# A change to a kernel

A Trainium2 kernel in raw Bass. Each change is traced through the code before it is run; then its result is given, and at the end why.

## The inputs

The reference program's inputs, by name, type and shape:

~~~text
x: float32 [8, 96, 64, 64]
L0_conv_in_proj_w: float32 [384, 96]
L0_conv_conv_w: float32 [192, 1, 4]
L0_conv_conv_b: float32 [192]
L0_conv_x_proj_w: float32 [38, 192]
L0_conv_dt_proj_w: float32 [192, 6]
L0_conv_dt_proj_b: float32 [192]
L0_conv_A_log: float32 [192, 16]
L0_conv_D: float32 [192]
L0_conv_out_proj_w: float32 [96, 192]
L0_conv_ln_gamma: float32 [96]
L0_conv_ln_beta: float32 [96]
L1_attn_Wqkv: float32 [96, 288]
L1_attn_bqkv: float32 [288]
L1_attn_Wff: float32 [96, 96]
L1_attn_bff: float32 [96]
L1_ffn_W1: float32 [384, 96]
L1_ffn_b1: float32 [384]
L1_ffn_W2: float32 [96, 384]
L1_ffn_b2: float32 [96]
~~~

## The kernel

This version passes the check below. Parts that the changes do not touch are left out, as marked.

~~~python
import numpy as np
import concourse.bass as bass
from concourse import mybir
from contextlib import ExitStack
B, C, L = 8, 96, 4096
INNER, STATE, TAPS, RANK = 192, 16, 4, 6
HEADS, HIDDEN = 6, 384
T = 512
CH = L // T
HALO = TAPS - 1
S = T + 1
LOW = 128
HIGH = INNER - LOW
NSUB = 4
QUADS = 6
QUAD = 4
BLOCKS = QUADS * QUAD
LEAD = 2
ROW = C * L // 128
GT = ROW // CH
FIRST = 3
ZS = 3
XS = 3
LINEAR = 40.0
H = T // 2
W2 = T + H
SPIN = 256
AHEAD = 2
# ... lines 29 to 34 stand in the diff
NDA = 2
FEED_PE = [("apply", 0), ("up1", 4), ("down", 5), ("var", 2), ("up0", 3), ("up2", 3), ("cen", 1)]
FEED_ACT = [("hc1", 4), ("yc", 5), ("ln", 2), ("rs", 2), ("hc0", 3), ("sq", 1), ("hc2", 3)]
FEED_DVE = [("q8", 3), ("x2", 0), ("hb0", 4), ("hb2", 4), ("hb1", 4), ("h8", 4), ("yb", 5)]
OVER = 1
def build(nc, I, cols, out):
    f32, f16 = mybir.dt.float32, mybir.dt.float16
    fp8 = mybir.dt.float8e5
    ALU = mybir.AluOpType
# ... lines 44 to 46 left out
    with ctx:
# ... lines 48 to 51 left out
        def sem(name):
            return ctx.enter_context(nc.semaphore(name))
        LAST = B * CH - 1
# ... lines 55 to 65 left out
        def place(k):
            return (k if known(k) else k.c) % CH
        def there(k):
            return not known(k) or 0 <= k <= LAST
        def early(k):
            return not known(k) or 0 <= k <= LAST - CH
        def leading(k):
            return 0 < k < CH + 1
        def inside(k):
# ... lines 75 to 80 stand in the diff
            return k * per + more if known(k) else k.first[per] + (k.c * per + more)
        def kept(k):
            return count(k, 16, 16 * (CH + 2) + 16)
        class Progress:
            def __init__(self, name, per=1, exists=there):
                self.sem, self.per, self.exists = sem(name), per, exists
            def at(self, k, n=None):
                return count(k, self.per, LEAD * self.per + (self.per if n is None else n))
        class ByBatch(Progress):
            def at(self, k, n=None):
                return batch(k) * self.per + (LEAD * self.per + (self.per if n is None else n))
        class Ahead(Progress):
            def at(self, k):
                return count(k, 1, LEAD + 1 - FIRST * CH)
        R = sb("R", [128, QUADS, QUAD, S])
        flat = R[:, :, :, :].rearrange("p s q t -> p (s q t)")
        gx = [flat[:, n * ROW:(n + 1) * ROW].rearrange("p (k t) -> p k t", t=T) for n in range(FIRST)]
        stage = flat[:, FIRST * ROW:QUADS * QUAD * S]
# ... lines 99 to 113 left out
        wz, cb, dsk, wx, one_row, dtw = (W[n] for n in ("wz_in", "conv_b", "D", "wx", "one_row", "dtw"))
# ... lines 115 to 142 left out
        Bs = sb("Bs", [128, 2, 2, T])
# ... lines 144 to 147 left out
        us = sb("us", [128, QUADS, T])
        D = sb("D", [128, NDBU, QUAD, T + 1])[:, :, :, 0:T]
        bc_d = nc.dram_tensor("bc_d", (2, 2, STATE, T), f32).ap()
        lo_d = nc.dram_tensor("lo_d", (2, 2, 32, QUAD, T), f32).ap()
# ... lines 152 to 176 left out
        Y, PB, G0, G1, G2, G3 = bank("Y"), bank("PB"), bank("G0"), bank("G1"), bank("G2"), bank("G3")
# ... lines 178 to 180 left out
        gx_in = [sem("gx_in0"), sem("gx_in1"), sem("gx_in2"), sem("gx_in3")]
        g_stats = sem("g_stats")
        s_in = sem("s_in")
        passed = sem("passed")
        x_in, xq_in = sem("x_in"), sem("xq_in")
        bc_out, sp_out = sem("bc_out"), [sem("dl_out"), sem("du_out")]
        b_in = [sem("b_in0"), sem("b_in1")]
        c_in = [sem("c_in0"), sem("c_in1")]
# ... lines 189 to 194 stand in the diff
        x1_in, th_in = sem("x1_in"), sem("th_in")
        late_x, late_t = sem("late_x"), sem("late_t")
        normed = Progress("normed")
        gset = ByBatch("gset")
        gn_mean, gn_dev = Ahead("gn_mean"), Ahead("gn_dev")
        gn_aggr, gn_mm, gn_act = ByBatch("gn_aggr"), ByBatch("gn_mm", 2), ByBatch("gn_act", 6, later)
        front_mm = Progress("front_mm", 4)
        front_ev = Progress("front_ev", 4)
        silued = Progress("silued", 2)
        back_mm = Progress("back_mm", 3)
        st_done = Progress("st_done")
        sp_done = Progress("sp_done", 3)
        dl_done, du_done = Progress("dl_done"), Progress("du_done")
        exp_done = Progress("exp_done", BLOCKS)
        b_put = Progress("b_put", 3)
        dbu_d, dbu_p = Progress("dbu_d", 3), Progress("dbu_p", 3)
        scanned = Progress("scanned", BLOCKS)
        hc_done = Progress("hc_done", QUADS)
        summed = Progress("summed", QUADS)
        skipped = Progress("skipped")
        gated = Progress("gated", 2)
        post_mm = Progress("post_mm", 6)
        post_act = Progress("post_act", 5)
        post_ln = Progress("post_ln", 2)
        post_dve = Progress("post_dve", 4)
        fold_mm, fold_ev = ByBatch("fold_mm", 4), ByBatch("fold_ev", 4, early)
        f_apply, last_tokens = sem("f_apply"), sem("last_tokens")
        f_x2, f_cen, f_sq, f_var = (Progress(n, 1, inside) for n in ("f_x2", "f_cen", "f_sq", "f_var"))
        f_ln, f_rs, f_q8 = (Progress(n, 1, inside) for n in ("f_ln", "f_rs", "f_q8"))
        f_up, f_h16, f_hb, f_h8 = (
            Progress("f_up", 3, inside), Progress("f_h16", 3, inside), Progress("f_hb", 3, inside),
            Progress("f_h8", 1, inside))
        f_down, f_y16, f_yb, f_out = (Progress(n, 1, inside) for n in ("f_down", "f_y16", "f_yb", "f_out"))
        by_act = [normed, gset, gn_mean, gn_dev, gn_act, front_ev, silued, st_done, sp_done, b_put, exp_done, post_act,
                  post_ln, f_sq, f_ln, f_rs, f_h16, f_hb, f_h8, f_y16, f_yb]
        by_dve = [gn_aggr, dl_done, dbu_d, scanned, gated, post_dve, f_q8, f_out, fold_ev]
        by_pe = [gn_mm, front_mm, back_mm, summed, skipped, post_mm, fold_mm, f_x2, f_cen, f_var, f_up, f_down]
        by_pool = [du_done, dbu_p, hc_done]
        def credit(eng, sems):
            for s in sems:
                eng.sem_inc(s.sem, LEAD * s.per)
        block = ctx.enter_context(nc.Block())
        def own_wait(eng):
            eng.sem_inc(passed, 1)
        EXP_LN, SILU = "natural_log_exp_and_others", "silu_and_others"
        PERS = (1, 2, 3, 4, 5, 6, 16, BLOCKS, 32)
        def iterations(eng, iteration, begin=-AHEAD, end=LAST + 1 + ON):
            for g in range(begin, end):
                iteration(g)
        def freed(progress, k, n=None):
            if not progress.exists(k):
# ... lines 246 to 251 stand in the diff
            for s in range(len(ks) + max(lag for _, lag in order)):
                for name, lag in order:
                    if 0 <= s - lag < len(ks):
                        steps[name](ks[s - lag])
        LEFT = list(range(LAST + 1 - CH - OVER, LAST + 1))
        LATE_CEN, LATE_VAR, LATE_UP, LATE_APPLY, LATE_DOWN = (G0, G1), G2, (DA[0], DA[1], Y), PB, G3
        def x1_of(m):
            if known(m) and m == LAST:
                return x1[:, :]
            return xt[:, m % XS, :] if early(m) else tx[:, place(m), :]
        def tokens_of(m):
            if known(m) and m == LAST:
# ... lines 264 to 269 left out
        def low(buf, s):
            return buf[:, 0:QUAD, :]
        def high(buf):
            return buf[:, QUAD:QUADS, :].unsqueeze(1).to_broadcast([128, 2, 2, T])
        def shaped(quad, s):
            return quad if s in LOWS else quad.rearrange("p (w i) t -> p w i t", i=2)
        def of_states(buf, s):
            if s in LOWS:
                h, w = LOWS[s]
                return buf[:, h, w, :].unsqueeze(1).to_broadcast([128, QUAD, T])
            return buf[:, HIGHS[s], :, :].unsqueeze(2).to_broadcast([128, 2, 2, T])
# ... lines 281 to 283 left out
        def _(sp_eng):
# ... lines 285 to 307 left out
            def load_stats(k):
                sp_eng.wait_ge(gn_dev.sem, gn_dev.at(k - 1))
# ... lines 310 to 312 left out
            def keep_x1(k):
                if not known(k) or k < LAST:
                    sp_eng.wait_ge(post_dve.sem, post_dve.at(k, 2))
# ... lines 316 to 318 left out
            def keep_th(k):
                if not known(k) or k < LAST:
                    sp_eng.wait_ge(post_dve.sem, post_dve.at(k, 3))
# ... lines 322 to 324 left out
            def spill_bc(k):
                sp_eng.wait_ge(st_done.sem, st_done.at(k))
                if there(k - 2):
                    for n in range(2):
                        sp_eng.wait_ge(b_in[n], count(k - 2, 16, 16))
                        sp_eng.wait_ge(c_in[n], count(k - 2, 16, 16))
# ... lines 331 to 336 left out
            def spill(k, w):
                done, src, spread_in = ((dl_done, dl, d_in), (du_done, du, u_in))[w]
                p = place(k) % 2
                sp_eng.wait_ge(done.sem, done.at(k))
                if there(k - 2):
                    for n in range(2):
                        sp_eng.wait_ge(spread_in[n], count(k - 2, 16, 16))
                sp_eng.dma_start(lo_d[p, w].rearrange("e i t -> (e i) t"), src[:, part(0)]).then_inc(sp_out[w], 16)
                spill_high(p, w, src)
            def first_spills():
# ... lines 347 to 349 left out
                for w, done, src in ((0, dl_done, dl), (1, du_done, du)):
                    sp_eng.wait_ge(done.sem, done.at(0))
                    sp_eng.sem_inc(sp_out[w], 16)
                    spill_high(0, w, src)
            def copies(src, n):
                return src.rearrange("e i t -> e (i t)").unsqueeze(1).to_broadcast([32, NSUB, n * T])
            def spread(k, w, n, dst, landed):
# ... lines 357 to 359 left out
                else:
                    sp_eng.wait_ge(sp_out[w], count(k, 48, 48))
                if n == 0:
                    sp_eng.dma_start(dst[:, 0:QUAD, :], copies(lo_d[p, w], QUAD)).then_inc(landed[0], 16)
                else:
                    sp_eng.dma_start(dst[:, QUAD:QUADS, :], copies(hi_d[p, w], 2)).then_inc(landed[1], 16)
            def spread_delta(k, n):
                sp_eng.wait_ge(exp_done.sem, exp_done.at(k - 1, (4, 6)[n] * QUAD))
                spread(k, 0, n, ds, d_in)
            def spread_du(k, n):
                if n == 0:
                    sp_eng.wait_ge(dbu_d.sem, dbu_d.at(k - 1))
                sp_eng.wait_ge(dbu_p.sem, dbu_p.at(k - 1, 1 + 2 * n))
                spread(k, 1, n, us, u_in)
# ... lines 374 to 376 left out
            def load_b(k, n):
                sp_eng.wait_ge(bc_out, count(k, 16, 16))
                sp_eng.wait_ge(dbu_d.sem, dbu_d.at(k - 1, 2 + n))
                sp_eng.wait_ge(dbu_p.sem, dbu_p.at(k - 1, 2 + n))
                sp_eng.dma_start(Bs[:, n, :, :].rearrange("p w t -> p (w t)"),
                                 states(place(k) % 2, 0, n)).then_inc(b_in[n], 16)
            def load_c(k, n):
                sp_eng.wait_ge(bc_out, count(k, 16, 16))
# ... lines 385 to 400 left out
            def store(m):
                sp_eng.wait_ge(f_out.sem, f_out.at(m))
# ... lines 403 to 405 left out
            def load_late():
                sp_eng.wait_ge(summed.sem, summed.at(LAST))
                sp_eng.wait_ge(x1_out, kept(LAST - 1))
                sp_eng.wait_ge(th_out, kept(LAST - 1))
# ... lines 410 to 413 left out
            def iteration(g):
# ... lines 415 to 461 left out
                if known(g) and g == LAST + 1:
                    load_late()
            iterations(sp_eng, iteration)
            for m in LEFT[OVER:]:
                sp_eng.wait_ge(f_out.sem, f_out.at(m))
                t = place(m) * T
                sp_eng.dma_start(out[batch(m), :, t:t + T], x1_of(m)).then_inc(o_out, 16)
            sp_eng.wait_ge(o_out, kept(LAST))
        @block.gpsimd
        def _(pool):
            credit(nc.gpsimd, by_pool)
            def first_delta_u():
                pool.wait_ge(dl_low, 1)
                pool.wait_ge(silued.sem, silued.at(0, 1))
                nc.gpsimd.tensor_tensor(du[:, part(0)], dl[:, part(0)], u[:, 0, part(0)], ALU.mult).then_inc(du_low, 1)
                pool.wait_ge(dl_done.sem, dl_done.at(0))
                nc.gpsimd.tensor_tensor(du[:, part(1)], dl[:, part(1)], u[:, 0, part(1)], ALU.mult).then_inc(du_done.sem, 1)
            def delta_u(k):
# ... lines 480 to 482 left out
                    pool.wait_ge(low_out[1], 16)
                pool.wait_ge(dl_done.sem, dl_done.at(k))
                pool.wait_ge(silued.sem, silued.at(k, 1))
                if there(k - 1):
                    pool.wait_ge(sp_out[1], count(k - 1, 48, 48))
                nc.gpsimd.tensor_tensor(du[:, :], dl[:, :], u[:, place(k) % 2, :], ALU.mult)\
                    .then_inc(du_done.sem, 1)
            def inputs(k, s, done=dbu_p.sem):
# ... lines 491 to 496 stand in the diff
                pool.wait_ge(scanned.sem, scanned.at(k, QUAD * (s + 1)))
                pool.wait_ge(c_in[pair(s)], count(k, 16, 16))
                nc.gpsimd.tensor_tensor(shaped(R[:, s, :, 0:T], s), shaped(R[:, s, :, 1:S], s), of_states(Cs, s),
                                        ALU.mult).then_inc(hc_done.sem, 1)
            def iteration(g):
                if there(g - 1):
                    product(g - 1, 5)
                if there(g):
# ... lines 505 to 518 left out
            def late_result(m):
                pool.wait_ge(f_yb.sem, f_yb.at(m))
                pool.wait_ge(f_x2.sem, f_x2.at(m))
                nc.gpsimd.tensor_tensor(x1_of(m), y16[:, :], x1_of(m), ALU.add).then_inc(f_out.sem, 1)
# ... lines 523 to 525 left out
        def _(act):
            credit(nc.scalar, by_act)
# ... lines 528 to 534 left out
            def chunk_mean(k):
                act.wait_ge(s_in, count(k, 16, 16 - 16 * FIRST * CH))
                if place(k) == 0:
                    act.wait_ge(gn_aggr.sem, gn_aggr.at(k - CH))
                i, j = place(k) // 2, 3 * (place(k) % 2)
                nc.scalar.activation(xg[:, :], xg[:, :], ACT.Identity, scale=1.0 / GT,
                                     accum_out=bsa[:, i, j + 1:j + 2]).then_inc(gn_mean.sem, 1)
            def chunk_dev(k):
                act.wait_ge(gn_mean.sem, gn_mean.at(k))
                i, j = place(k) // 2, 3 * (place(k) % 2)
                nc.scalar.activation(xg[:, :], xg[:, :], ACT.Square, scale=-1.0 * GT, bias=bsa[:, i, j + 1:j + 2],
                                     accum_out=bsa[:, i, j + 2:j + 3]).then_inc(gn_dev.sem, 1)
            def group_square(k, src, n):
                if n == 1:
                    act.wait_ge(gn_mm.sem, gn_mm.at(k, 1))
                    nc.scalar.activation(gt[:, 0:1], src[:, 0:1], ACT.Square).then_inc(gn_act.sem, 1)
                else:
                    act.wait_ge(gn_act.sem, gn_act.at(k, 1))
                    nc.scalar.activation(gt[:, 1:2], gt[:, 0:1], ACT.Identity,
                                         bias=mv[:, batch(k) % FIRST, 1:2]).then_inc(gn_act.sem, 1)
                    nc.scalar.activation(gt[0:C, 2:3], src[0:C, 1:2], ACT.Identity,
                                         scale=-1.0).then_inc(gn_act.sem, 1)
            def group_scale(k, src, n):
                if n == 1:
                    act.wait_ge(gn_mm.sem, gn_mm.at(k, 2))
                    nc.scalar.activation(gt[0:C, 3:4], src[0:C, 0:1], ACT.Ln,
                                         bias=epsn[0:C, :]).then_inc(gn_act.sem, 1)
                elif n == 2:
                    act.wait_ge(gn_act.sem, gn_act.at(k, 4))
                    nc.scalar.activation(gsc[:, :], gt[0:C, 3:4], ACT.Exp, scale=-0.5).then_inc(gn_act.sem, 1)
                else:
                    act.wait_ge(gn_act.sem, gn_act.at(k, 5))
                    nc.scalar.activation(gsh[:, :], gt[0:C, 2:3], ACT.Identity,
                                         scale=gsc[:, :]).then_inc(gn_act.sem, 1)
            for n in range(1, 3):
                group_square(0, G0, n)
            for n in range(1, 4):
                group_scale(0, G1, n)
            def set_batch(k):
                act.wait_ge(gn_act.sem, gn_act.at(k))
                nc.scalar.copy(cgs[:, 0:1], gsc[:, :])
                nc.scalar.copy(cgs[:, 1:2], gsh[:, :]).then_inc(gset.sem, 1)
                act.wait_ge(gset.sem, gset.at(k))
            def norm(k):
                if place(k) == 0:
                    set_batch(k)
                act.wait_ge(x_in, count(k, 16, 16))
                lo = HALO if place(k) == 0 else 0
                if lo:
                    act.wait_ge(front_mm.sem, front_mm.at(k - 1))
                    nc.scalar.copy(un[:, 0:HALO], zero[0:C, 0:HALO])
                nc.scalar.activation(un[:, lo:], un[:, lo:], ACT.Identity, bias=cgs[:, 1:2],
                                     scale=cgs[:, 0:1]).then_inc(normed.sem, 1)
            def front_evac(k, n, src):
                evac(k, n, src, n + 1)
            def evac(k, n, src, after):
                act.wait_ge(front_mm.sem, front_mm.at(k, after))
                if n == 0:
                    act.wait_ge(silued.sem, silued.at(k - 1, 1 if k == 1 else None))
                if n in (0, 3):
                    v = n // 3
                    nc.scalar.activation(raw[:, 0, part(v)], src[:, 0:T - H * v], ACT.Identity,
                                         bias=cb[:, v:v + 1]).then_inc(front_ev.sem, 1)
                else:
                    v = n - 1
                    nc.scalar.copy(raw[:, 1, part(v)], src[:, 0:T - H * v]).then_inc(front_ev.sem, 1)
            def silu_u(k, after=None):
                act.wait_ge(front_ev.sem, front_ev.at(k, after))
                act.wait_ge(skipped.sem, skipped.at(k - 2))
                act.wait_ge(du_done.sem, du_done.at(k - 2))
                nc.scalar.activation(u[:, place(k) % 2, :], raw[:, 0, :], ACT.Silu).then_inc(silued.sem, 1)
            def silu(k):
                silu_u(k)
                if there(k - ZS):
                    act.wait_ge(gated.sem, gated.at(k - ZS))
                nc.scalar.activation(z[:, k % ZS, :], raw[:, 1, :], ACT.Silu).then_inc(silued.sem, 1)
                nc.scalar.preload_act_table_set(EXP_LN)
            def state_rows(k, src):
                act.wait_ge(back_mm.sem, back_mm.at(k, 1))
                act.wait_ge(back_mm.sem, back_mm.at(k - 1))
                if there(k - 1):
                    act.wait_ge(bc_out, count(k - 1, 16, 16))
                nc.scalar.activation(st[:, :], src[:, :], ACT.Identity, bias=one_row).then_inc(st_done.sem, 1)
            def parts(k, v, src):
                act.wait_ge(back_mm.sem, back_mm.at(k, 2 + v))
                act.wait_ge(du_done.sem, du_done.at(k - 1))
                if there(k - 1):
                    act.wait_ge(sp_out[0], count(k - 1, 48, 48))
                if k == 1:
                    act.wait_ge(low_out[0], 16)
                nc.scalar.activation(dl[:, part(v)], src[:, 0:T - H * v], ACT.Exp).then_inc(sp_done.sem, 1)
            def softplus(k):
                act.wait_ge(sp_done.sem, sp_done.at(k, 2))
                nc.scalar.activation(dl[:, :], dl[:, :], ACT.Ln, bias=1.0).then_inc(sp_done.sem, 1)
            def put_b(k, s):
                if k == 0 and s == 1:
                    return
                h, w = LOWS[s]
# ... lines 633 to 640 stand in the diff
                    act.wait_ge(d_in[0 if s in LOWS else 1], count(k, 16, 16))
                act.wait_ge(scanned.sem, scanned.at(k, j + 1 - NDA))
                i = q if s in LOWS else QUAD + q % 2
                nc.scalar.activation(DA[j % NDA][:, :], ds[:, i, :], ACT.Exp,
                                     scale=A[:, j:j + 1]).then_inc(exp_done.sem, 1)
            def square(k, n, src):
                act.wait_ge(post_mm.sem, post_mm.at(k, 1 + 2 * n))
                act.wait_ge(post_mm.sem, post_mm.at(k, 2) if n else post_mm.at(k - 1, 4))
                nc.scalar.activation(sq[:, :], src[0:C, :], ACT.Square).then_inc(post_act.sem, 1)
            def inv_ln(k, n, src):
                act.wait_ge(post_mm.sem, post_mm.at(k, 2 + 2 * n))
                act.wait_ge(post_dve.sem, post_dve.at(k, 1) if n else post_dve.at(k - 1, 3))
                nc.scalar.activation(rs[:, :], src[0:C, :], ACT.Ln, bias=epsn[0:C, :]).then_inc(post_ln.sem, 1)
            def inv_std(k, n):
                act.wait_ge(post_ln.sem, post_ln.at(k, n + 1))
                nc.scalar.activation(rs[:, :], rs[:, :], ACT.Exp, scale=-0.5).then_inc(post_act.sem, 1)
            def token_copy(k, src):
                act.wait_ge(post_mm.sem, post_mm.at(k, 5))
                act.wait_ge(post_mm.sem, post_mm.at(k - 1, 6))
                nc.scalar.copy(tT[:, :, 0:C], src[:, 0:4 * C].rearrange("p (a c) -> p a c", c=C))\
                    .then_inc(post_act.sem, 1)
# ... lines 662 to 665 left out
            def inv_ln_x2(m, src):
                act.wait_ge(f_var.sem, f_var.at(m))
                act.wait_ge(f_q8.sem, f_q8.at(m - 1))
# ... lines 669 to 672 left out
            def hidden(m, n, src):
                act.wait_ge(f_up.sem, f_up.at(m, n + 1))
                act.wait_ge(f_h8.sem, f_h8.at(m - 1))
                nc.scalar.copy(h16[:, n, :], src[:, :]).then_inc(f_h16.sem, 1)
# ... lines 677 to 684 left out
                nc.scalar.activation(h8[:, :, :], h16[:, :, :], ACT.Relu, saturate=False).then_inc(f_h8.sem, 1)
            def output(m, src):
                act.wait_ge(f_down.sem, f_down.at(m))
                act.wait_ge(f_out.sem, f_out.at(m - 1))
                nc.scalar.copy(y16[:, :], src[0:C, :]).then_inc(f_y16.sem, 1)
            def output_bias(m):
                act.wait_ge(f_y16.sem, f_y16.at(m))
                nc.scalar.activation(y16[:, :], y16[:, :], ACT.Identity, bias=b2q[:, :]).then_inc(f_yb.sem, 1)
# ... lines 693 to 708 stand in the diff
                    group_square(g + 3, PB, 1)
                    group_square(g + 3, PB, 2)
                decay(g, 1, 3)
# ... lines 712 to 719 stand in the diff
                    group_scale(g + 3, PB, 3)
                put_b(g, 3)
                decay(g, 2, 2)
                square(g - 1, 0, G1)
                decay(g, 2, 3)
                norm(g + 2)
                inv_ln(g - 1, 0, G3)
                inv_std(g - 1, 0)
# ... lines 728 to 736 left out
                front_evac(g + 2, 0, G3)
                decay(g, 4, 1)
                front_evac(g + 2, 1, G1)
# ... lines 740 to 742 left out
                front_evac(g + 2, 2, G3)
# ... lines 744 to 750 left out
            def iteration(g):
                if leading(g):
# ... lines 753 to 756 left out
                if there(g + 1) and g > 0:
                    front_evac(g + 1, 3, G1)
# ... lines 759 to 772 left out
                if place(g + 3) == 0 and later(g + 3):
                    group_square(g + 3, PB, 1)
                if there(g):
                    decay(g, 1, 2)
                if place(g + 3) == 0 and later(g + 3):
                    group_square(g + 3, PB, 2)
                if there(g):
                    decay(g, 1, 3)
                if inside(g - 11):
                    output(g - 11, G1)
# ... lines 783 to 791 left out
                if place(g + 3) == 0 and later(g + 3):
                    group_scale(g + 3, PB, 1)
                if there(g):
                    decay(g, 2, 2)
                if there(g - 1):
                    square(g - 1, 0, G1)
# ... lines 798 to 807 left out
                if place(g + 3) == 0 and later(g + 3):
                    group_scale(g + 3, PB, 2)
# ... lines 810 to 813 left out
                if place(g + 3) == 0 and later(g + 3):
                    group_scale(g + 3, PB, 3)
# ... lines 816 to 823 left out
                if there(g + 2):
                    front_evac(g + 2, 0, G3)
# ... lines 826 to 832 left out
                if there(g + 2):
                    front_evac(g + 2, 1, G1)
# ... lines 835 to 838 left out
                if there(g + 2):
                    front_evac(g + 2, 2, G3)
# ... lines 841 to 870 left out
            def ending():
                k, m = LAST, LEFT[0] - 1
# ... lines 873 to 875 left out
                output(m - 1, G1)
# ... lines 877 to 882 left out
                inv_ln(k, 1, G1)
# ... lines 884 to 894 left out
            def beginning():
                nc.scalar.copy(un[:, 0:HALO], zero[0:C, 0:HALO])
                act.wait_ge(x_in, 16)
                act.wait_ge(gn_act.sem, gn_act.at(0))
                nc.scalar.activation(un[:, HALO:], un[:, HALO:], ACT.Identity, bias=gsh[:, :],
                                     scale=gsc[:, :]).then_inc(normed.sem, 1)
                nc.scalar.preload_act_table_set(SILU)
                set_batch(0)
                for v, src in enumerate((G3, G1)):
                    act.wait_ge(front_mm.sem, front_mm.at(0, 1 + v))
                    last = nc.scalar.activation(u[:, 0, part(v)], src[:, 0:T - H * v], ACT.Silu, bias=cb[:, v:v + 1])
                    if v == 0:
                        last.then_inc(front_ev.sem, 2)
                    else:
                        last.then_inc(silued.sem, 1)
# ... lines 910 to 912 left out
                for v in range(2):
                    act.wait_ge(front_mm.sem, front_mm.at(0, 3 + v))
                    nc.scalar.copy(z[:, 0, part(v)], DA[v][:, 0:T - H * v]).then_inc(front_ev.sem, 1)
                norm(1)
                parts(0, 0, G3)
                act.wait_ge(sp_done.sem, sp_done.at(0, 1))
                nc.scalar.activation(dl[:, part(0)], dl[:, part(0)], ACT.Ln, bias=1.0).then_inc(soft_low, 1)
                parts(0, 1, G0)
                act.wait_ge(sp_done.sem, sp_done.at(0, 2))
                nc.scalar.activation(dl[:, part(1)], dl[:, part(1)], ACT.Ln, bias=1.0).then_inc(sp_done.sem, 1)
# ... lines 923 to 926 left out
                act.wait_ge(front_ev.sem, front_ev.at(0))
                nc.scalar.activation(z[:, 0, :], z[:, 0, :], ACT.Silu).then_inc(silued.sem, 1)
                evac(1, 3, G1, 4)
# ... lines 930 to 934 left out
            iterations(act, iteration, 0, LAST + 1)
# ... lines 936 to 941 left out
        def _(dve):
# ... lines 943 to 947 left out
            def stats(n, parts):
                per = ROW // T // len(parts)
                if n:
                    dve.wait_ge(gn_aggr.sem, gn_aggr.at(CH * n - CH))
# ... lines 952 to 957 left out
                nc.vector.bn_aggr(mv[:, n, :], bst[:, :, :]).then_inc(gn_aggr.sem, 1)
# ... lines 959 to 964 left out
            credit(nc.vector, by_dve)
# ... lines 966 to 968 left out
            for t in range(TAPS):
                step(nc.vector.tensor_tensor(wcv[:, t, :], wxm, cwb[:, t, :], ALU.mult))
# ... lines 971 to 973 left out
            for v in range(2):
                step(nc.vector.tensor_scalar(wd[:, v, :], wd[:, v, :], dsk[:, v:v + 1], None, ALU.mult))
            step(nc.vector.tensor_scalar(wom[:, :], wom[:, :], 1.0 / C, None, ALU.mult))
            for v in range(3):
                step(nc.vector.tensor_scalar(wo[:, v, :], wo[:, v, :], wom[:, v:v + 1], None, ALU.subtract))
            step(nc.vector.tensor_scalar(w1q[:, :], w1f, 1.0, None, ALU.mult, saturate=False))
            step(nc.vector.tensor_scalar(w2q[:, :, :], w2f, 1.0, None, ALU.mult, saturate=False))
            step(nc.vector.tensor_scalar(b1h[:, :], b1f, 1.0, None, ALU.mult, saturate=False))
            step(nc.vector.tensor_scalar(b2h[:, :], b2f, 1.0, None, ALU.mult, saturate=False))
# ... lines 983 to 986 left out
            wf = PB[0:C + 1, 0:2 * C].rearrange("p (v c) -> p v c", c=C)
# ... lines 988 to 990 left out
            def aggregate(k):
                if known(k) and k < FIRST * CH:
                    return
                dve.wait_ge(gn_dev.sem, gn_dev.at(k + CH - 1))
                dve.wait_ge(gn_act.sem, gn_act.at(k - CH))
                own_wait(nc.vector)
                nc.vector.bn_aggr(mv[:, batch(k) % FIRST, :], bsa[:, :, :]).then_inc(gn_aggr.sem, 1)
            def inputs(k, s):
                dve.wait_ge(scanned.sem, scanned.at(k, QUAD * (s + 1 - NDBU)))
                if k == 0 and s == 1:
                    return
                dve.wait_ge(b_put.sem, b_put.at(k, BY_DVE[s]))
                dve.wait_ge(u_in[0], count(k, 16, 16))
# ... lines 1004 to 1009 stand in the diff
                if q == 0:
                    if k == 0 and s == 1:
                        dve.wait_ge(first_quad, 1)
                    elif s in BY_DVE:
                        dve.wait_ge(dbu_d.sem, dbu_d.at(k, BY_DVE[s]))
# ... lines 1015 to 1020 stand in the diff
            def delta(k, *src):
                for v in range(2):
                    if v or k:
                        dve.wait_ge(sp_done.sem, sp_done.at(k))
                    else:
                        dve.wait_ge(soft_low, 1)
                    last = nc.vector.scalar_tensor_tensor(out=dl[:, part(v)], in0=dl[:, part(v)],
                                                          scalar=LINEAR, in1=src[v][:, 0:T - H * v], op0=ALU.min, op1=ALU.max)
                    if k == 0 and v == 0:
                        last.then_inc(dl_low, 1)
                last.then_inc(dl_done.sem, 1)
                if known(k) and k == 0:
                    stats(2, gx_in[3:4])
            def gate(k, v):
                dve.wait_ge(summed.sem, summed.at(k, 4 + 2 * v))
                dve.wait_ge(post_mm.sem, post_mm.at(k - 1, 1))
                nc.vector.tensor_tensor(yv[:, part(v)], Y[:, 0:T - H * v], z[:, k % ZS, part(v)], ALU.mult).then_inc(gated.sem, 1)
            def scale_out(k, o):
                dve.wait_ge(post_act.sem, post_act.at(k, 2))
                nc.vector.scalar_tensor_tensor(out=o[0:C, :], in0=o[0:C, :], scalar=gam, in1=rs[:, :],
                                               op0=ALU.mult, op1=ALU.mult).then_inc(post_dve.sem, 1)
            def add_x(k, o):
                dve.wait_ge(post_dve.sem, post_dve.at(k, 1))
                dve.wait_ge(xq_in, count(k, 16, 16))
                nc.vector.scalar_tensor_tensor(out=x1[:, :], in0=o[0:C, :], scalar=bet, in1=xq[:, :],
                                               op0=ALU.add, op1=ALU.add).then_inc(post_dve.sem, 1)
            def token_norm(k, o):
                dve.wait_ge(post_act.sem, post_act.at(k, 4))
# ... lines 1049 to 1051 left out
                nc.vector.tensor_tensor(th[0:C, :], o[0:C, :], rs[:, :], ALU.mult).then_inc(post_dve.sem, 1)
            def gram(k, o):
                dve.wait_ge(post_mm.sem, post_mm.at(k, 6))
                dve.wait_ge(post_dve.sem, post_dve.at(k - 1))
                if place(k) == 0:
                    nc.vector.tensor_copy(G[:, :], o[0:C + 1, 0:C + 1]).then_inc(post_dve.sem, 1)
                else:
                    nc.vector.tensor_tensor(G[:, :], o[0:C + 1, 0:C + 1], G[:, :], ALU.add)\
                        .then_inc(post_dve.sem, 1)
            def fold(k, n, o):
                dve.wait_ge(fold_mm.sem, fold_mm.at(k, n))
                both = o[0:C + 1, 0:2 * C].rearrange("p (v c) -> p v c", c=C)
                if n == 1:
                    nc.vector.tensor_copy(ga[:, :], o[0:C + 1, 0:C]).then_inc(fold_ev.sem, 1)
                elif n == 2:
                    nc.vector.tensor_tensor(gk[:, :], o[0:C, 0:C], mask, ALU.mult).then_inc(fold_ev.sem, 1)
                elif n == 3:
                    nc.vector.tensor_copy(gp[0:C, :, :], both[0:C]).then_inc(fold_ev.sem, 1)
                else:
                    if there(k - CH - 1):
                        dve.wait_ge(f_x2.sem, f_x2.at(k - CH - 1))
                    nc.vector.tensor_copy(MT[:, batch(k) % 2, :, :], both).then_inc(fold_ev.sem, 1)
            def norm_x2(m, o):
# ... lines 1075 to 1077 left out
                nc.vector.tensor_tensor(q8[:, :], o[0:C, :], frs[:, :], ALU.mult, saturate=False).then_inc(f_q8.sem, 1)
            def result(m, o):
                dve.wait_ge(f_x2.sem, f_x2.at(m))
                dve.wait_ge(f_yb.sem, f_yb.at(m))
                nc.vector.tensor_tensor(x1_of(m), o[0:C, :], y16[:, :], ALU.add).then_inc(f_out.sem, 1)
            def iteration(g):
                if place(g + 3) == 0 and later(g + 3):
# ... lines 1085 to 1095 left out
                if place(g - 10) == 0 and early(g - 10):
                    fold(g - 10, 4, G1)
                if there(g):
                    scan(g, 0, 3)
                if inside(g - 12):
                    result(g - 12, G2)
                if there(g - 1):
                    gate(g - 1, 1)
                if there(g):
                    scan(g, 1, 0)
# ... lines 1106 to 1111 stand in the diff
                if there(g):
                    scan(g, 2, 1)
                if there(g + 1):
                    delta(g + 1, G3, G0)
                if there(g):
                    scan(g, 2, 2)
                    inputs(g, 3)
                    scan(g, 2, 3)
                if there(g - 1):
                    scale_out(g - 1, G1)
                if there(g):
                    scan(g, 3, 0)
                if there(g - 1):
                    add_x(g - 1, G1)
# ... lines 1126 to 1151 left out
            def ending():
                k, m = LAST, LEFT[0] - 1
# ... lines 1154 to 1157 left out
                gram(k - 1, PB)
# ... lines 1159 to 1164 left out
                result(m - 1, PB)
                last_copy(DA[1])
                gram(k, G1)
                for n in range(1, 5):
                    fold(LEFT[OVER], n, DA[1])
            def last_copy(src):
                dve.wait_ge(post_mm.sem, post_mm.at(LAST, 5))
                dve.wait_ge(post_mm.sem, post_mm.at(LAST - 1, 6))
                nc.vector.tensor_copy(tT[:, :, 0:C], src[:, 0:4 * C].rearrange("p (a c) -> p a c", c=C))\
                    .then_inc(last_tokens, 1)
            iterations(dve, iteration, end=LAST + 1)
# ... lines 1176 to 1198 left out
        def _(pe):
# ... lines 1200 to 1208 left out
            def group_centre(k, o):
                pe.wait_ge(gn_aggr.sem, gn_aggr.at(k))
# ... lines 1211 to 1213 left out
            def group_var(k, o):
                pe.wait_ge(gn_act.sem, gn_act.at(k, 3))
# ... lines 1216 to 1220 left out
            group_var(0, G1)
            spin(5, Y, *ones)
            pe.wait_ge(gn_act.sem, gn_act.at(0, 4))
            pe.wait_ge(w_conv, 1)
            def conv(k, v, o, taps=range(TAPS)):
                for t in taps:
                    if t == 0:
                        pe.wait_ge(normed.sem, normed.at(k))
# ... lines 1229 to 1243 left out
            def x_proj(k, o):
                pe.wait_ge(silued.sem, silued.at(k, 1))
# ... lines 1246 to 1250 left out
            def dt_proj(k, v, o):
                if k == 0 and v == 0:
                    spin(2, Y, *ones)
                pe.wait_ge(st_done.sem, st_done.at(k))
# ... lines 1255 to 1260 left out
            def sum_states(k, s):
                pe.wait_ge(hc_done.sem, hc_done.at(k, s + 1))
                if s == 0:
                    pe.wait_ge(gated.sem, gated.at(k - 1))
                for q in range(QUAD):
# ... lines 1266 to 1272 left out
            def add_skip(k, v):
                if v:
                    pe.wait_ge(gated.sem, gated.at(k, 1))
# ... lines 1276 to 1281 left out
            def out_proj(k, o):
                pe.wait_ge(gated.sem, gated.at(k))
# ... lines 1284 to 1288 left out
            def variance(k, n, o):
                pe.wait_ge(post_act.sem, post_act.at(k, 3 if n else 1))
                one(o[0:C, :], avg, sq[:, :]).then_inc(post_mm.sem, 1)
            def centre(k, o):
                pe.wait_ge(post_dve.sem, post_dve.at(k, 2))
                one(o[0:C, :], cen, x1[:, :]).then_inc(post_mm.sem, 1)
            def to_tokens(k, o):
                pe.wait_ge(post_dve.sem, post_dve.at(k, 3))
# ... lines 1297 to 1299 left out
            def gram(k, o):
                if k == LAST:
                    pe.wait_ge(last_tokens, 1)
                else:
                    pe.wait_ge(post_act.sem, post_act.at(k, 5))
# ... lines 1305 to 1307 left out
            def fold(k, n, o):
                both = o[0:C + 1, 0:2 * C].rearrange("p (v c) -> p v c", c=C)
                if n == 1:
                    pe.wait_ge(post_dve.sem, post_dve.at(k + CH - 1))
                else:
                    pe.wait_ge(fold_ev.sem, fold_ev.at(k, n - 1))
# ... lines 1314 to 1322 left out
            def landed(m):
# ... lines 1324 to 1326 left out
                elif m < LAST:
# ... lines 1328 to 1330 left out
                else:
                    pe.wait_ge(post_dve.sem, post_dve.at(m, 3))
                    pe.wait_ge(post_mm.sem, post_mm.at(m, 3))
            def centre_x2(m, o):
                if place(m) == 0:
                    pe.wait_ge(fold_ev.sem, fold_ev.at(m))
# ... lines 1337 to 1350 left out
            def up(m, n, o):
                pe.wait_ge(f_q8.sem, f_q8.at(m))
# ... lines 1353 to 1360 left out
            def iteration(g):
# ... lines 1362 to 1366 left out
                if place(g - 10) == 0 and early(g - 10):
                    freed(front_ev, g + 1, 4)
                    fold(g - 10, 4, G1)
                if inside(g - 12):
                    ((place(g - 10) == 0 and freed(fold_ev, g - 10, 3)) or freed(f_h16, g - 11, 3)
                     or freed(post_ln, g - 2, 2) or freed(f_h16, g - 11, 1) or freed(f_q8, g - 11)
                     or freed(post_dve, g - 3, 4) or freed(post_act, g - 3, 5) or freed(f_out, g - 13))
# ... lines 1374 to 1376 left out
                if there(g + 1):
                    (freed(post_dve, g - 2, 3) or (place(g - 10) == 0 and freed(fold_ev, g - 10, 1))
                     or freed(f_ln, g - 11) or freed(dl_done, g))
                    x_proj(g + 1, G0)
                if there(g - 2):
                    (freed(f_out, g - 12) or (place(g - 10) == 0 and freed(fold_ev, g - 10, 3))
                     or freed(f_h16, g - 11, 3) or freed(post_ln, g - 2, 2))
                    to_tokens(g - 2, G2)
                if place(g + 3) == 0 and later(g + 3):
                    pe.wait_ge(dbu_d.sem, dbu_d.at(g, BY_DVE[1]))
                    group_centre(g + 3, PB)
                if there(g + 1):
                    (freed(f_h16, g - 11, 2)
                     or freed(front_ev, g + 1, 3))
                    dt_proj(g + 1, 0, G3)
                if inside(g - 11):
                    ((place(g - 10) == 0 and freed(fold_ev, g - 10, 4)) or freed(front_ev, g + 1, 4)
                     or freed(front_ev, g + 1, 2)
                     or freed(post_dve, g - 2, 2) or freed(f_y16, g - 12))
                    down(g - 11, G1)
                if there(g + 1):
                    freed(st_done, g + 1)
                    dt_proj(g + 1, 1, G0)
                if there(g - 2):
                    freed(post_act, g - 2, 5)
                    gram(g - 2, G2)
                if place(g + 3) == 0 and later(g + 3):
                    group_var(g + 3, PB)
                if there(g - 1):
                    (freed(f_y16, g - 11) or (place(g - 10) == 0 and freed(fold_ev, g - 10, 4))
                     or freed(front_ev, g + 1, 4))
                    out_proj(g - 1, G1)
                if inside(g - 10):
                    freed(post_dve, g - 2, 4)
                    centre_x2(g - 10, G2)
                if there(g - 1):
                    (freed(dl_done, g + 1)
                     or freed(f_h16, g - 11, 2))
                    variance(g - 1, 0, G3)
                if inside(g - 10):
                    freed(dl_done, g + 1) or freed(st_done, g + 1) or freed(post_dve, g - 2, 3)
                    variance_x2(g - 10, G0)
                if there(g + 2):
                    freed(post_ln, g - 1, 1) or freed(dl_done, g + 1)
                    conv(g + 2, 0, G3)
                if place(g - 9) == 0 and early(g - 9):
                    freed(f_ln, g - 10) or freed(dl_done, g + 1)
# ... lines 1424 to 1426 left out
                if there(g + 2):
                    (freed(post_dve, g - 1, 2) or freed(f_y16, g - 11)
                     or (place(g - 10) == 0 and freed(fold_ev, g - 10, 4)) or freed(front_ev, g + 1, 4))
                    z_proj(g + 2, 0, G1)
                if place(g - 9) == 0 and early(g - 9):
                    freed(front_ev, g + 2, 1)
                    fold(g - 9, 2, G3)
                if there(g - 1):
                    ((place(g - 9) == 0 and freed(fold_ev, g - 9, 1)) or freed(f_ln, g - 10)
                     or freed(dl_done, g + 1))
                    centre(g - 1, G0)
                if there(g + 2):
                    (place(g - 9) == 0 and freed(fold_ev, g - 9, 2)) or freed(front_ev, g + 2, 1)
                    z_proj(g + 2, 1, G3)
                if inside(g - 10):
                    freed(f_q8, g - 10)
# ... lines 1443 to 1445 left out
                if inside(g - 10):
                    (freed(front_ev, g + 2, 3) or (place(g - 9) == 0 and freed(fold_ev, g - 9, 2))
                     or freed(front_ev, g + 2, 1) or freed(post_ln, g - 1, 1) or freed(dl_done, g + 1)
                     or freed(f_h16, g - 11, 2))
                    up(g - 10, 1, G3)
                if there(g - 1):
                    freed(f_h16, g - 10, 1) or freed(f_q8, g - 10) or freed(post_dve, g - 2, 4)
                    variance(g - 1, 1, G2)
                if there(g + 2):
                    freed(front_ev, g + 2, 2)
                    conv(g + 2, 1, G1, (0, 1))
# ... lines 1457 to 1467 left out
                if there(g + 2):
                    conv(g + 2, 1, G1, (2, 3))
            def ending():
                k, m = LAST, LEFT[0] - 1
# ... lines 1472 to 1477 left out
                gram(k - 1, PB)
                out_proj(k, DA[0])
                pe.wait_ge(post_dve.sem, post_dve.at(k - 1, 2))
                down(m - 1, G1)
                pe.wait_ge(f_h16.sem, f_h16.at(m - 1, 2))
                variance(k, 0, G3)
                pe.wait_ge(f_out.sem, f_out.at(m - 2))
                centre_x2(m, G2)
                pe.wait_ge(post_dve.sem, post_dve.at(k - 1))
                x2_tokens(m - 1, PB)
                centre(k, DA[1])
                pe.wait_ge(post_act.sem, post_act.at(k - 1, 5))
                variance_x2(m, G0)
                pe.wait_ge(f_y16.sem, f_y16.at(m - 1))
                variance(k, 1, G1)
                x2_x1(m - 1, PB)
# ... lines 1494 to 1501 left out
                gram(k, G1)
                x2_x1(m, Y)
                for n in range(1, 5):
                    fold(LEFT[OVER], n, DA[1])
                    if n < 4:
                        spin(1, G1, *weights)
                down(m, G3)
            def beginning():
                conv(0, 0, G3)
                conv(0, 1, G1)
# ... lines 1512 to 1515 left out
                pe.wait_ge(front_ev.sem, front_ev.at(0, 1))
                dt_proj(0, 0, G3)
                dt_proj(0, 1, G0)
                one(PB[0:C + 1, 0:2 * C].rearrange("p (v c) -> p v c", c=C), wfT, idcen).then_inc(w_fold, 1)
                conv(1, 0, G2)
                pe.wait_ge(front_ev.sem, front_ev.at(0))
                z_proj(1, 0, DA[0])
                z_proj(1, 1, DA[1])
                conv(1, 1, G1)
            beginning()
            iterations(pe, iteration, 0, LAST + 1)
# ... lines 1527 to 1533 left out
            def late_centre(m):
                pe.wait_ge(f_x2.sem, f_x2.at(m))
                pe.wait_ge(f_q8.sem, f_q8.at(m - 2))
# ... lines 1537 to 1546 left out
            pe.wait_ge(fold_ev.sem, fold_ev.at(LAST))
# ... lines 1548 to 1550 left out
def kernel(x, L0_conv_in_proj_w, L0_conv_conv_w, L0_conv_conv_b, L0_conv_x_proj_w, L0_conv_dt_proj_w,
# ... lines 1552 to 1567 left out
    for s in range(QUADS):
        for q in range(QUAD):
# ... lines 1570 to 1607 left out
    kept = {
        "off_group": consts["off_group"], "of_group": consts["of_group"], "A_log": np.asarray(L0_conv_A_log)[chans, states],
        "conv_b": cols_of(np.asarray(L0_conv_conv_b)[chan], 2), "wz_in": win[:, INNER + ychan],
        "wx": wx, "one_row": consts["one_row"], "dtw": dtw, "D": cols_of(np.asarray(L0_conv_D)[chan], 2),
# ... lines 1612 to 1624 left out
    def side_by_side(tensors):
        width = sum(int(np.prod(np.shape(a)[1:])) for a in tensors.values())
        whole, where, at = np.zeros((128, width), np.float32), {}, 0
# ... lines 1628 to 1648 left out
~~~

## The check

Each version is built for the chip and then run in the instruction-level simulator with its race detector on. The run must end, and the outputs must be finite and agree with the reference within bounds. A version can fail by a data race, a semaphore race, a deadlock, NaN or inf, wrong values, a read of memory that it has not written, or a refusal by the build. The simulator fills memory that was never written with NaN and refuses most reads of bytes that still belong to an earlier tile.

## Change 1, to the kernel above

~~~diff
--- before.py
+++ after.py
@@ -29,6 +29,7 @@
 ON = 5
 LOWS = {0: (0, 0), 1: (0, 1), 2: (1, 0), 3: (1, 1)}
 HIGHS = {4: 0, 5: 1}
+SHARE = 128
 BY_DVE = {0: 1, 1: 2, 3: 3}
 BY_POOL = {2: 1, 4: 2, 5: 3}
 NDBU = 3
@@ -75,6 +76,8 @@
             return 0 <= k <= LAST - CH - OVER
         def later(k):
             return not known(k) or CH <= k <= LAST
+        def shares(k):
+            return leading(k) and not (place(k + 3) == 0 and later(k + 3))
         def ahead(k):
             return not known(k) or FIRST * CH <= k <= LAST
         def count(k, per, more=0):
@@ -189,6 +192,7 @@
         d_in = [sem("d_in0"), sem("d_in1")]
         u_in = [sem("u_in0"), sem("u_in1")]
         first_quad = sem("first_quad")
+        end_b, end_d = sem("end_b"), sem("end_d")
         soft_low, dl_low, du_low = sem("soft_low"), sem("dl_low"), sem("du_low")
         low_out = [sem("dl_low_out"), sem("du_low_out")]
         o_out, x1_out, th_out = sem("o_out"), sem("x1_out"), sem("th_out")
@@ -246,6 +250,8 @@
                 return False
             nc.tensor.wait_ge(progress.sem, progress.at(k, n))
             return True
+        def ends(k):
+            return sum(shares(j) for j in range(k + 1))
         def steps_to(k, s):
             return 2 if known(k) and k == 0 and s == 3 else 1
         def skewed(ks, steps, order):
@@ -491,6 +497,10 @@
                 pool.wait_ge(scanned.sem, scanned.at(k, QUAD * (s + 1 - NDBU)))
                 pool.wait_ge(b_in[pair(s)], count(k, 16, 16))
                 pool.wait_ge(u_in[0 if s in LOWS else 1], count(k, 16, 16))
+                if s == 2 and shares(k):
+                    nc.gpsimd.tensor_tensor(D[:, 2, :, 0:T - SHARE], us[:, 0:QUAD, 0:T - SHARE],
+                                            Bs[:, 1, 0, 0:T - SHARE].unsqueeze(1).to_broadcast([128, QUAD, T - SHARE]), ALU.mult).then_inc(done, 1)
+                    return
                 nc.gpsimd.tensor_tensor(shaped(D[:, s % NDBU, :, :], s), low(us, s) if s in LOWS else high(us),
                                         of_states(Bs, s), ALU.mult).then_inc(done, 1)
             def product(k, s):
@@ -633,8 +643,14 @@
                 if s == 3 and place(k + 3) == 0 and later(k + 3):
                     act.wait_ge(gn_act.sem, gn_act.at(k + 3, 4))
                 act.wait_ge(b_in[h], count(k, 16, 16))
+                if s == 3 and shares(k):
+                    act.wait_ge(end_d, ends(k))
                 act.wait_ge(dbu_d.sem, dbu_d.at(k, BY_DVE[s] - steps_to(k, s)))
                 nc.scalar.copy(PB[:, :], Bs[:, h, w, :]).then_inc(b_put.sem, steps_to(k, s))
+            def put_end_b(k):
+                act.wait_ge(b_in[1], count(k, 16, 16))
+                act.wait_ge(dbu_d.sem, dbu_d.at(k, BY_DVE[1] - (1 if k == 0 else 0)))
+                nc.scalar.copy(PB[:, T - SHARE:], Bs[:, 1, 0, T - SHARE:]).then_inc(end_b, 1)
             def decay(k, s, q):
                 j = QUAD * s + q
                 if q == 0:
@@ -693,16 +709,18 @@
             def leading_iteration(g):
                 put_b(g, 1)
                 decay(g, 0, 1)
-                front_evac(g + 1, 3, G1)
                 if there(g - 2):
                     inv_std(g - 2, 1)
                 decay(g, 0, 2)
+                front_evac(g + 1, 3, G1)
                 decay(g, 0, 3)
                 silu(g + 1)
                 decay(g, 1, 0)
                 decay(g, 1, 1)
+                decay(g, 1, 2)
+                if shares(g):
+                    put_end_b(g)
                 state_rows(g + 1, G0)
-                decay(g, 1, 2)
                 if there(g - 2):
                     token_copy(g - 2, G2)
                 if place(g + 3) == 0 and later(g + 3):
@@ -712,8 +730,8 @@
                 parts(g + 1, 0, G3)
                 decay(g, 2, 0)
                 parts(g + 1, 1, G0)
+                decay(g, 2, 1)
                 softplus(g + 1)
-                decay(g, 2, 1)
                 if place(g + 3) == 0 and later(g + 3):
                     group_scale(g + 3, PB, 1)
                     group_scale(g + 3, PB, 2)
@@ -1004,6 +1022,12 @@
                 nc.vector.tensor_tensor(D[:, s % NDBU, :, :], low(us, s),
                                         PB[:, :].unsqueeze(1).to_broadcast([128, QUAD, T]), ALU.mult)\
                     .then_inc(dbu_d.sem, steps_to(k, s))
+            def last_inputs(k):
+                dve.wait_ge(scanned.sem, scanned.at(k - 1))
+                dve.wait_ge(end_b, ends(k))
+                dve.wait_ge(u_in[0], count(k, 16, 16))
+                nc.vector.tensor_tensor(D[:, 2, :, T - SHARE:], us[:, 0:QUAD, T - SHARE:],
+                                        PB[:, T - SHARE:].unsqueeze(1).to_broadcast([128, QUAD, SHARE]), ALU.mult).then_inc(end_d, 1)
             def scan(k, s, q):
                 j = QUAD * s + q
                 dve.wait_ge(exp_done.sem, exp_done.at(k, j + 1))
@@ -1015,6 +1039,8 @@
                     else:
                         dve.wait_ge(dbu_p.sem, dbu_p.at(k, BY_POOL[s]))
                     dve.wait_ge(summed.sem, summed.at(k - 1, s + 1))
+                if s == 2 and q == 0 and shares(k):
+                    dve.wait_ge(end_d, ends(k))
                 before = 0.0 if place(k) == 0 else R[:, s, q, T:S]
                 nc.vector.tensor_tensor_scan(R[:, s, q, 1:S], DA[j % NDA][:, :], D[:, s % NDBU, q, :], before,
                                              ALU.mult, ALU.add).then_inc(scanned.sem, 1)
@@ -1106,6 +1132,8 @@
                     scan(g, 1, 1)
                     scan(g, 1, 2)
                     scan(g, 1, 3)
+                    if shares(g):
+                        last_inputs(g)
                     scan(g, 2, 0)
                 if there(g - 2):
                     gram(g - 2, G2)
~~~

### Trace

1. The hunks, in order.
- `SHARE = 128`: a constant splitting T = 512 into columns 0:384 and 384:512.
- `shares(k)`: a predicate over chunks.
- `end_b`, `end_d`: two new semaphores.
- `ends(k)`: the count of sharing chunks up to k.
- Pool `inputs`: for s = 2 in sharing chunks, writes only D[:, 2, :, 0:384] from `us` and Bs[:, 1, 0], then increments `done`.
- ACT `put_b`: for s = 3, an added wait on `end_d`. New `put_end_b` copies Bs[:, 1, 0, 384:] into PB[:, 384:].
- ACT `leading_iteration`: `front_evac(g+1,3,G1)` moves behind `inv_std` and `decay(g,0,2)`, `state_rows` moves behind `decay(g,1,2)`, `softplus` moves behind `decay(g,2,1)`, and `put_end_b` is inserted.
- DVE: new `last_inputs` writes D[:, 2, :, 384:] from `us` and PB and increments `end_d`.
- DVE `scan`: an added wait on `end_d` for s = 2, q = 0.
- DVE `iteration`: `last_inputs(g)` between `scan(g,1,3)` and `scan(g,2,0)`.

2. The predicate. `leading` is 0 < k < 9. `place(k+3) == 0 and later(k+3)` holds at k = 5 (5+3 = 8 = CH). So sharing chunks are 1, 2, 3, 4, 6, 7, 8, and `ends` gives 1, 2, 3, 4, 5, 6, 7 for them. `shares(0)` is False, so `range(k + 1)` adds nothing for 0. Each sharing chunk adds one to `end_b` and one to `end_d`, neither is credited, and both waits ask for `ends(k)`. The counts agree. All three engines must take the same branch for each k. Pool and DVE test `shares` directly. ACT tests it inside `leading_iteration`, entered through `if leading(g):`, and `shares` implies `leading`. The body of lines 753-756 is left out, but the printed guard covers every sharing chunk.

3. Shapes and legality. Pool: out [128,4,384], in0 `us[:, 0:QUAD, 0:384]`, in1 broadcast to [128,4,384], all SBUF. It touches no PSUM. DVE: out [128,4,128] in SBUF, one SBUF input and one PSUM input (PB). The Trainium skill's PSUM page allows at most one PSUM tensor input for VectorE, and that holds. ACT writes PB as the existing full-width copy does. A narrow write would be wrong there; whether PB is 4-byte depends on `bank`, whose line is left out, but the slice changes neither the dtype nor the bank, and it starts at element 384, an aligned place. `LOWS[2] = (1, 0)`, so Bs[:, 1, 0] is the state row that `of_states(Bs, 2)` used. The values are the same.

4. Does D[:, 2] get fully written before its scan? Take k = 1. Pool writes 0:384 and increments `dbu_p`, and DVE writes 384:512 and increments `end_d`. `scan(1,2,0)` waits `dbu_p.at(k, BY_POOL[2])` = first Pool increment and `end_d >= 1`. Scans q = 1..3 follow those waits on the same queue. The RAW on the same engine is covered by an explicit semaphore wait, as the Trainium skill's VectorE page requires. Closed by `dve.wait_ge(end_d, ends(k))`.

5. Does either half overwrite data still being scanned? D[2] was last used by s = 5 of chunk k-1. Pool waits `scanned.at(k, QUAD * (2 + 1 - 3))` = all 24 scans of k-1. DVE waits `scanned.at(k - 1)`, the same number. The two writers touch disjoint columns, so no order between them is needed. Later, Pool's `inputs(k,5)` rewrites D[2] after `scanned.at(k, 12)`, which is past all s = 2 scans and thus past `last_inputs`. Closed.

6. The PB bank. Writers and readers in chunk k: `put_b(k,0)`, DVE `inputs(k,0)`, `put_b(k,1)`, `inputs(k,1)`, `put_end_b`, `last_inputs`, `put_b(k,3)`, `inputs(k,3)`. Could `put_end_b` write while DVE still reads for s = 1? It waits `dbu_d.at(k, BY_DVE[1])` = 2 within chunk k, posted by the s = 1 product, so the bank is quiet. Could `put_b(k,3)` overwrite PB during `last_inputs`? `act.wait_ge(end_d, ends(k))` stands before the copy. Could `last_inputs` read the s = 1 contents? It waits `end_b`, posted by the copy itself. PE uses PB in iterations for `group_centre`/`group_var` only when `place(g + 3) == 0 and later(g + 3)`; chunk 5 does so and does not share. The PE `wf` product into PB belongs to the beginning, before iteration 0. The uses in `ending` are long after chunk 8. No collision.

7. Is the source of `last_inputs`, `us` low half, kept? `spread_du(k+1, 0)` waits `dbu_d.at(k)` (3) and `dbu_p.at(k, 1)`. The third `dbu_d` comes from `inputs(k,3)`, which waits `b_put` 3, which ACT posts only after waiting `end_d >= ends(k)`. So completion of `last_inputs` is before the spread by semaphores, not merely by issue order. Its arrival is covered by `u_in[0]` at `count(k, 16, 16)`. Closed.

8. Is Bs[:, 1, 0] kept for ACT's read? `load_b(k+1, 1)` waits `dbu_d.at(k, 3)` and `dbu_p.at(k, 3)`. The first implies `b_put` 3, hence `end_d`, hence `end_b`, hence completion of `put_end_b`. The load itself is awaited by `b_in[1]`. No increment of the next load can meet that wait early, for the same reason.

9. Deadlock over the new semaphores, g = 1. ACT reaches `put_end_b` after `decay(g,1,2)` (j = 6), which waits 5 scans, so `scan(1,0)`. The wait for `dbu_d` 2 needs the s = 1 product, whose PB came from `put_b(g,1)` at the top; `scan(g,1,0)` already waits for this product. ACT then issues `decay(g,1,3)`, which waits 6 scans. DVE scans (1,3), then finds `end_b` posted. ACT's `decay(2,0)` needs 7 scans and `decay(2,1)` needs 8. Then `put_b(g,3)` waits `end_d`, which sits right after scan 8 and before `scan(2,0)`; nothing in `last_inputs` needs ACT beyond `put_end_b`. `decay(2,2)` needs scan 9, which needs `end_d` and `exp_done` 9, both available. No cycle.

10. Moved `softplus`. DVE order is `scan(2,0)`, `gram`, `scan(2,1)`, `delta(g+1)`. `delta` needs `softplus`, which now follows `decay(2,1)`; that needs only scan (1,3). Both needs run forward. Its input `sp_done.at(k, 2)` comes from `parts`, still ahead.

11. Moved `state_rows`. It now depends on `scan(g,1,0)`, behind which stands `gate(g-1,1)`, waiting `summed.at(g-1, 6)` and `post_mm.at(g-2, 1)`. Does that PE sum come behind `dt_proj(g+1,0,G3)`, which waits `st_done`? The calls of `sum_states` lie in omitted lines. However, `out_proj(g-1)` waits `gated.at(g-1)`, and the printed PE lines between that `dt_proj` and `out_proj` hold no `sum_states`. The last sum must therefore precede `dt_proj`, or the passing order could not finish. `post_mm` of g-2 belongs to PE iteration g-1. No cycle.

12. Moved `front_evac(g+1,3,G1)`. It now follows `decay(0,2)`, needing `scan(g,0,0)`. Next users of `front_ev.at(g+1,4)` are `silu(g+1)`, still later in ACT, and PE's reuse of G1 at `out_proj(g-1)`. `x_proj(g+1)` waits `silued` anyway, so this creates no earlier need. DVE lines 1085-1095 are left out, so waits before scan (0,0) cannot all be read; the printed `scan` waits ask for `exp_done` 1, `dbu_d` 1 and an old `summed`. `inv_std` reads and writes `rs`, disjoint from `raw`, so swapping them is harmless. The table sets are unaffected: Identity stands in every set, and Exp/Ln stay before the next SILU use.

13. Weighing. The riskiest new access is ACT's tail write into PB between the s = 1 and s = 3 products; it is closed in front by `dbu_d.at(k, BY_DVE[1] ...)` and behind by `act.wait_ge(end_d, ends(k))`. The second is D[2] shared by two engines, closed by the double wait in `scan`. What remains uncertain is a hidden ordering around the moved ACT steps. The forecast is that the version passes.

Verdict before the run: it passes the check (chance of passing: 91 in 100).

### Result

The version passed the check.

## Why change 1 passed

A near version deadlocked:

~~~text
DeadlockException: Deadlock detected!
simulate(): machine quiescent with 5 timeline(s) still parked — deadlock:
  Core 0: DVE waits for ACT, ACT waits for DVE.
  Core 0: DVE is stuck at I-16528 (EventSemaphore, just before kernel.py:1032): end_b (Sem130) is 3 and must be >= 4. ACT I-7050 (TensorCopy, kernel.py:656) would add 1, but comes 54 instructions after I-6959, where ACT is stuck; 5 more instructions would add to it.
  Core 0: ACT is stuck at I-6959 (EventSemaphore, just before kernel.py:652): end_d (Sem131) is 2 and must be >= 4. DVE I-16529 (TensorTensor, kernel.py:1032) would add 1, but comes 1 instruction after I-16528, where DVE is stuck; 6 more instructions would add to it.
[cut]
~~~

From that version to this one:

~~~diff
--- before.py
+++ after.py
@@ -193,5 +193,5 @@
         u_in = [sem("u_in0"), sem("u_in1")]
         first_quad = sem("first_quad")
-        end_b, end_d = Progress("end_b"), Progress("end_d")
+        end_b, end_d = sem("end_b"), sem("end_d")
         soft_low, dl_low, du_low = sem("soft_low"), sem("dl_low"), sem("du_low")
         low_out = [sem("dl_low_out"), sem("du_low_out")]
@@ -230,7 +230,7 @@
             Progress("f_h8", 1, inside))
         f_down, f_y16, f_yb, f_out = (Progress(n, 1, inside) for n in ("f_down", "f_y16", "f_yb", "f_out"))
-        by_act = [end_b, normed, gset, gn_mean, gn_dev, gn_act, front_ev, silued, st_done, sp_done, b_put, exp_done, post_act,
+        by_act = [normed, gset, gn_mean, gn_dev, gn_act, front_ev, silued, st_done, sp_done, b_put, exp_done, post_act,
                   post_ln, f_sq, f_ln, f_rs, f_h16, f_hb, f_h8, f_y16, f_yb]
-        by_dve = [end_d, gn_aggr, dl_done, dbu_d, scanned, gated, post_dve, f_q8, f_out, fold_ev]
+        by_dve = [gn_aggr, dl_done, dbu_d, scanned, gated, post_dve, f_q8, f_out, fold_ev]
         by_pe = [gn_mm, front_mm, back_mm, summed, skipped, post_mm, fold_mm, f_x2, f_cen, f_var, f_up, f_down]
         by_pool = [du_done, dbu_p, hc_done]
@@ -251,9 +251,6 @@
             nc.tensor.wait_ge(progress.sem, progress.at(k, n))
             return True
-        def seen(k):
-            n = 1
-            while k + n <= LAST and not shares(k + n):
-                n += 1
-            return n
+        def ends(k):
+            return sum(shares(j) for j in range(k + 1))
         def steps_to(k, s):
             return 2 if known(k) and k == 0 and s == 3 else 1
@@ -648,5 +645,5 @@
                 act.wait_ge(b_in[h], count(k, 16, 16))
                 if s == 3 and shares(k):
-                    act.wait_ge(end_d.sem, end_d.at(k))
+                    act.wait_ge(end_d, ends(k))
                 act.wait_ge(dbu_d.sem, dbu_d.at(k, BY_DVE[s] - steps_to(k, s)))
                 nc.scalar.copy(PB[:, :], Bs[:, h, w, :]).then_inc(b_put.sem, steps_to(k, s))
@@ -654,5 +651,5 @@
                 act.wait_ge(b_in[1], count(k, 16, 16))
                 act.wait_ge(dbu_d.sem, dbu_d.at(k, BY_DVE[1] - (1 if k == 0 else 0)))
-                nc.scalar.copy(PB[:, T - SHARE:], Bs[:, 1, 0, T - SHARE:]).then_inc(end_b.sem, seen(k))
+                nc.scalar.copy(PB[:, T - SHARE:], Bs[:, 1, 0, T - SHARE:]).then_inc(end_b, 1)
             def decay(k, s, q):
                 j = QUAD * s + q
@@ -1028,8 +1025,8 @@
             def last_inputs(k):
                 dve.wait_ge(scanned.sem, scanned.at(k - 1))
-                dve.wait_ge(end_b.sem, end_b.at(k))
+                dve.wait_ge(end_b, ends(k))
                 dve.wait_ge(u_in[0], count(k, 16, 16))
                 nc.vector.tensor_tensor(D[:, 2, :, T - SHARE:], us[:, 0:QUAD, T - SHARE:],
-                                        PB[:, T - SHARE:].unsqueeze(1).to_broadcast([128, QUAD, SHARE]), ALU.mult).then_inc(end_d.sem, seen(k))
+                                        PB[:, T - SHARE:].unsqueeze(1).to_broadcast([128, QUAD, SHARE]), ALU.mult).then_inc(end_d, 1)
             def scan(k, s, q):
                 j = QUAD * s + q
@@ -1044,5 +1041,5 @@
                     dve.wait_ge(summed.sem, summed.at(k - 1, s + 1))
                 if s == 2 and q == 0 and shares(k):
-                    dve.wait_ge(end_d.sem, end_d.at(k))
+                    dve.wait_ge(end_d, ends(k))
                 before = 0.0 if place(k) == 0 else R[:, s, q, T:S]
                 nc.vector.tensor_tensor_scan(R[:, s, q, 1:S], DA[j % NDA][:, :], D[:, s % NDBU, q, :], before,
~~~

The easiest place to break was the target of the new waits, because only chunks 1-4 and 6-8 post to `end_b` and `end_d`. Here `return sum(shares(j) for j in range(k + 1))` counts real posters. Neither semaphore is credited and each poster adds 1, so chunk 1 waits for 1 and chunk 6 for 5.

The near version used `Progress`. Its `at(k)` is k + LEAD + 1, so chunk 1 needs 4. The credit gives 2, and chunk 0 does not share, so it posts nothing. `seen(k)` makes up only for non-sharing chunks after a poster (chunk 4 adds 2 to cover 5), never for chunk 0 before the first.

After `put_end_b(1)`, `end_b` is 2 + 1 = 3. The message shows the same: "end_b (Sem130) is 3 and must be >= 4". DVE parks in `last_inputs`, so `end_d` keeps its credit of 2. ACT parks in `put_b(1,3)` at "is 2 and must be >= 4". The next increment of `end_b` lies behind ACT's own wait. The message leaves six ACT posters, which is seven less the one done.

The data hazards are closed separately: `dbu_d` orders the PB tail write after the product for s = 1. The `end_d` waits guard the PB rewrite and the scan of `D[:, 2]`.

On a chip. No chip run of this version is shown, and a pass in the simulator leaves that open.

The trace in hindsight. The forecast was right. Step 2 decided it: it lists the sharing chunks, gives `ends` as 1 to 7, and notes that the semaphores are uncredited with one post each. Steps 4 to 8 close the new accesses to D, PB, `us` and `Bs` by semaphore waits, and step 9 recounts correctly: the decays j = 6, 8 and 9 wait for 5, 7 and 8 scans. Step 11 inferred where `sum_states` is called from left-out lines. Step 12 left the DVE waits before the first scan unread, and step 3 left PB's dtype open. The pass settles the ordering doubts of 11 and 12 for the simulator.

To carry over. When a semaphore is posted only in some iterations, add up credit plus posts up to the first poster and after each gap, and compare with the wait target; a target linear in the chunk number also counts chunks skipped before the first post.
